# A change to a kernel

A Trainium2 kernel in raw Bass. Each change is traced through the code before it is run; then its result is given, and at the end why.

## The inputs

The reference program's inputs, by name, type and shape:

~~~text
x: float32 [64, 32, 256]
ctx_1024: float32 [64, 257, 256]
L0_xattn_Wq: float32 [256, 256]
L0_xattn_bq: float32 [256]
L0_xattn_Aq: float32 [8, 256]
L0_xattn_Bq: float32 [256, 8]
L0_xattn_Wk: float32 [256, 256]
L0_xattn_bk: float32 [256]
L0_xattn_Ak: float32 [8, 256]
L0_xattn_Bk: float32 [256, 8]
L0_xattn_Wv: float32 [256, 256]
L0_xattn_bv: float32 [256]
L0_xattn_Av: float32 [8, 256]
L0_xattn_Bv: float32 [256, 8]
L0_xattn_Wo: float32 [256, 256]
L0_xattn_bo: float32 [256]
L0_xattn_Ao: float32 [8, 256]
L0_xattn_Bo: float32 [256, 8]
L0_attn_ln1_g: float32 [256]
L0_attn_ln1_b: float32 [256]
L0_attn_ln2_g: float32 [256]
L0_attn_ln2_b: float32 [256]
L0_attn_tm_mu_k: float32 [256]
L0_attn_tm_mu_v: float32 [256]
L0_attn_tm_mu_r: float32 [256]
L0_attn_time_decay: float32 [256]
L0_attn_time_first: float32 [256]
L0_attn_Wk: float32 [256, 256]
L0_attn_Wv: float32 [256, 256]
L0_attn_Wr: float32 [256, 256]
L0_attn_Wo: float32 [256, 256]
L0_attn_router_w: float32 [256, 8]
L0_attn_cm_mu_k: float32 [8, 256]
L0_attn_cm_mu_r: float32 [8, 256]
L0_attn_eWk: float32 [8, 256, 512]
L0_attn_eWv: float32 [8, 512, 256]
L0_attn_eWr: float32 [8, 256, 256]
L0_ffn_w1s: float32 [256, 1024]
L0_ffn_w2s: float32 [256, 1024]
L0_ffn_w3s: float32 [1024, 256]
L0_ffn_W1: float32 [8, 256, 1024]
L0_ffn_W2: float32 [8, 256, 1024]
L0_ffn_W3: float32 [8, 1024, 256]
L0_ffn_Wg: float32 [256, 8]
~~~

## The kernel

This version passes the check below. Parts that the changes do not touch are left out, as marked.

~~~python
from contextlib import ExitStack
import concourse.bass as bass
from concourse import mybir
P = 128
F32 = mybir.dt.float32
BF16 = mybir.dt.bfloat16
I32 = mybir.dt.int32
U32 = mybir.dt.uint32
ALU = mybir.AluOpType
ACT = mybir.ActivationFunctionType
AX = mybir.AxisListType.X
EPS = 1e-5
# ... lines 13 to 16 left out
class Step:
    def __init__(self, trip, offset, ring):
        self.trip, self.offset, self.ring = trip, offset, ring
# ... lines 20 to 22 left out
    def back(self, k, count):
        s = Step(self.trip, self.offset - k, self.ring)
        return s if not isinstance(s.n, int) or 0 <= s.n < count else None
# ... lines 26 to 34 left out
def need(eng, sem, value):
    if not isinstance(value, int) or value > 0:
        eng.wait_ge(sem, value)
EARLY = 2 + 2 + 2 * 256
LATE = 2 * 8 + 6 + 12 + 32 + 2 * 256
def perceiver_block(nc, x_in, ctx_n, ctx_t, w_att, lora, early_in, late_in, w_mix,
                    w_moe, w1s, w2s, w3s, W1, W2, W3, Wg, out):
    BATCH, S, D = x_in.shape
    KD = D // P
    G = BATCH * S // P
# ... lines 45 to 48 left out
    R = lora.shape[0]
    E = Wg.shape[1]
    FK = (w_moe.shape[1] // E - KD * D) // (2 * KD)
# ... lines 52 to 54 left out
    TOK = BATCH * S
# ... lines 56 to 60 left out
    with cx, nc.allow_non_contiguous_dma(reason="per-channel vectors, one element a partition"):
        def sb(name, shape, dt=F32, where=cx):
            return where.enter_context(nc.sbuf_tensor(name, shape, dt))
        def sem(name):
            return cx.enter_context(nc.semaphore(name))
        banks = [cx.enter_context(nc.psum_tensor(f"bank{i}", [P, 512], F32)) for i in range(8)]
        def live(n):
            return n if 0 <= n < G else None
# ... lines 69 to 73 left out
        eps_pow = sb("eps_pow", [P, 1])
        x1 = sb("x1", [P, G, D])
        a_x2 = sb("a_x2", [P, G, D])
        xz = sb("xz", [P, G, D])
        iota_e = sb("iota_e", [P, E])
        tile_lo = sb("tile_lo", [P, G])
        NT1 = (2 * TOK - E) // P + E
# ... lines 81 to 87 left out
        before_m = sb("before_m", [P, P], BF16)
        ones_m = sb("ones_m", [P, P], BF16)
# ... lines 90 to 110 left out
        e_room = sb("e_room", [P, KD])
        e_top = sb("e_top", [P, 1])
        r_low = sb("r_low", [P, 1])
# ... lines 114 to 120 stand in the diff
        st3, mv3, rs3 = (sb(n, [P, 2, w]) for n, w in (("st3", 6), ("mv3", 2), ("rs3", 3)))
        CAP_T = TOK // P
        T_ROWS = (E * CAP_T + E) * P
        logits = sb("logits", [P, G, E])
        top = sb("top", [P, G, 8])
        top_at = sb("top_at", [P, 2, 8], U32)
        hot = sb("hot", [P, G, 2, E])
        listed = sb("listed", [P, G, 2], U32)
# ... lines 129 to 137 stand in the diff
        n_tiles, t_end, tile_w = sb("n_tiles", [P, E]), sb("t_end", [P, E]), sb("tile_w", [P, E])
        full_a, end_a, start_a = (sb(n, [P, E]) for n in ("full_a", "end_a", "start_a"))
        taken_a, lim_a = sb("taken_a", [P, E + 1]), sb("lim_a", [P, E])
# ... lines 141 to 150 left out
        class Carve:
            def __init__(self, arena, size, at=0):
                self.arena, self.size, self.at = arena, size, at
            def take(self, *shape):
# ... lines 155 to 157 left out
                lo, self.at = self.at, self.at + n
                assert self.at <= self.size, (self.at, self.size)
                flat = self.arena[:, lo:self.at]
# ... lines 161 to 163 left out
                return flat.rearrange(f"p ({names}) -> p {names}", **{"abcd"[i]: d for i, d in enumerate(shape)})
# ... lines 165 to 168 left out
        KEY_F, VAL_F = BG * KD * KW, BG * TC * D + D
# ... lines 170 to 173 left out
        hn, v_own, o_nat = (in_a.take(2, D) for _ in range(3))
# ... lines 175 to 193 left out
        ewr_sb = xz[:].rearrange("p c d -> p (c d)").rearrange("p (e k) -> p e k", e=E)
# ... lines 195 to 209 left out
        tab_e = nc.dram_tensor("tab_e", [T_ROWS, 2], I32).ap()
# ... lines 211 to 213 left out
            return one_sems[-1]
        def sems1(names):
# ... lines 216 to 221 stand in the diff
        po_id, dv_set, pe_lora, wneg_done, po_mix = sems1("po_id dv_set pe_lora wneg_done po_mix")
# ... lines 223 to 229 stand in the diff
        pe_z, pe_k, pe_vv, pe_r, pe_x, pe_e, pe_l, pe_rank, pe_tot = sems1(
            "pe_z pe_k pe_vv pe_r pe_x pe_e pe_l pe_rank pe_tot")
        ac_zin, ac_xn, ac_eb, ac_e, ac_er, ac_z3, ac_zT, ac_lg = sems1(
            "ac_zin ac_xn ac_eb ac_e ac_er ac_z3 ac_zT ac_lg")
        dv_dk, dv_aa, dv_ev, dv_den2, dv_rw, dv_x2, dv_mv, dv_mask, dv_prod, dv_slot, dv_map = sems1(
            "dv_dk dv_aa dv_ev dv_den2 dv_rw dv_x2 dv_mv dv_mask dv_prod dv_slot dv_map")
        po_set, po_num, po_v3, po_p3, po_r3, po_eg, po_ei, po_sum, po_tab = sems1(
            "po_set po_num po_v3 po_p3 po_r3 po_eg po_ei po_sum po_tab")
        m_pa, m_pr, m_ph, m_py, m_ap, m_asig, m_arelu, m_awk = sems1("m_pa m_pr m_ph m_py m_ap m_asig m_arelu m_awk")
        m_dd, m_dx, m_dsq, m_dy, m_mu, m_gap = sems1("m_dd m_dx m_dsq m_dy m_mu m_gap")
# ... lines 240 to 242 left out
        m_x12, dv_map_a, dv_cnt_a, pe_tot_a, po_tab_a = sems1("m_x12 dv_map_a dv_cnt_a pe_tot_a po_tab_a")
        rt_consts = sem("rt_consts")
        ld_s = sem("ld_s")
        bT, bQR, bS, bPL, bWV, bXO, bK, bVV = banks
# ... lines 247 to 251 left out
        CUT = 8
        TA = 9
        assert 2 * CUT - E + 1 >= TA
# ... lines 255 to 258 left out
        def upto(sem_of, eng, n):
            if n > 0:
                eng.wait_ge(sem_of, min(n, G))
# ... lines 262 to 271 left out
        def moe_pick(sp, tiles):
            for n in tiles:
                mapped(sp, n)
                if n == 0:
                    sp.wait_ge(po_tab_a, 2 * 16 * CUT)
                if n == TA:
                    sp.wait_ge(po_tab, 2 * 16 * (G - CUT))
                at = sp.value_load(place1[0:1, n:n + 1], min_val=0, max_val=T_ROWS // P - 1)
                sp.dma_start(pick[:, n], tab_e[bass.ds(at * P, P), :]).then_inc(picked_by(n)[0], 16)
        def moe_pool(pool):
            def gather(n):
                mapped(pool, n)
                if n in (0, TA):
                    for i in range(EI):
                        pool.wait_ge(ei_out[i], OUT_PER * len(range(i, G if n else CUT, EI)))
# ... lines 287 to 293 left out
                rows = (CUT if n < TA else G) * BG * SP1 - 1
# ... lines 295 to 377 left out
        def moe_scalar(act):
# ... lines 379 to 401 left out
            def step(m):
# ... lines 403 to 410 left out
                if m == TA + 1:
                    act.wait_ge(m_gap, 1)
                    for k in range(2):
                        nc.scalar.activation(gate[:, k], lead[:], ACT.Sigmoid, scale=1.0 - 2.0 * k)
            return step
        def moe_vector(dve):
            def row_numbers():
                def spread(o, v):
                    nc.vector.tensor_tensor(hot_moved, hot[:].rearrange("p g k e -> p (g k) e"),
                                            v.unsqueeze(1).to_broadcast([P, 2 * G, E]), ALU.mult)
# ... lines 421 to 425 left out
                nc.vector.scalar_tensor_tensor(moved_a[:], iota_e[:], -float(CAP_T), start_a[:], ALU.mult, ALU.add)
                dve.drain()
                nc.vector.scalar_tensor_tensor(moved[:], iota_e[:], -float(CAP_T), moved[:], ALU.mult, ALU.add)
                nc.vector.tensor_scalar(lim_a[:], iota_e[:], float(TOK), None, ALU.mult)
                dve.drain()
                nc.vector.tensor_scalar(moved[:], moved[:], float(TA), None, ALU.add)
                nc.vector.scalar_tensor_tensor(lim_a[:], taken_a[:, 0:E], float(P), lim_a[:], ALU.mult, ALU.add)
# ... lines 433 to 440 left out
                at = listed[:].rearrange("p g k -> p (g k)")
# ... lines 442 to 447 left out
                nc.vector.scalar_tensor_tensor(slot1[:].rearrange("p k g -> p g k"),
                                               moved_k[:].rearrange("p (g k) -> p g k", k=2), float(P), listed[:],
                                               ALU.mult, ALU.add)
            def mixed(n):
# ... lines 452 to 456 left out
                for i, o in enumerate((xk, xr)):
# ... lines 458 to 482 left out
        def mix_sync(sp):
            def load_x(i):
                lo, hi = X_PARTS[i]
                sp.dma_start(xz[:, lo:hi], x_nat[:, lo:hi]).then_inc(ld_x[i], 16)
# ... lines 487 to 494 left out
            load_x(0)
            sp.dma_start(w_T.rearrange("p i k o -> p (i k o)"), w_att).then_inc(ld_w, 16)
            load_keys(0)
            load_x(1)
            load_keys(1)
            sp.dma_start(late[:], late_in).then_inc(ld_y, 16)
            sp.dma_start(t_w[:].rearrange("p i k o -> p (i k o)"), w_mix).then_inc(ld_y, 16)
            load_keys(2)
# ... lines 503 to 512 stand in the diff
                    sp.dma_start(tab_e.rearrange("(p f) o -> p (f o)", p=P), zero_tab[:]).then_inc(zero_tab_out, 16)
                if g is not None:
# ... lines 515 to 520 left out
            for i, w in enumerate((w1s, w2s)):
# ... lines 522 to 525 left out
        def mix_pool(pool):
            nc.gpsimd.memset(ident[:], 0.0)
            nc.gpsimd.memset(eps_pow[:], -0.5)
# ... lines 529 to 547 left out
            def routing_constants():
                nc.gpsimd.memset(ones_m[:], 1.0)
                nc.gpsimd.memset(before_m[:], 1.0)
                nc.gpsimd.memset(earlier[:, 0], 0.0)
                nc.gpsimd.memset(ones_e[:], 1.0)
                pool.drain()
                nc.gpsimd.affine_select(out=before_m[:], in_=before_m[:], compare_op=ALU.is_gt, fill=0.0, base=0,
                                        pattern=[[1, P]], channel_multiplier=-1)
                nc.gpsimd.iota(iota_e[:], [[1, E]], base=0, channel_multiplier=0, allow_small_or_imprecise_dtypes=True)
# ... lines 557 to 564 left out
                pool.wait_ge(pe_lora, 4)
                for t in xn:
                    nc.gpsimd.memset(t[:, :, :, 0:1], 0.0)
# ... lines 568 to 582 stand in the diff
                need(pool, ac_a, n - 1)
                nc.gpsimd.tensor_scalar(r[:, 0:1], v, EPS, None, ALU.add).then_inc(po_v1, 1)
                pool.wait_ge(po_v1, n + 1)
                nc.gpsimd.tensor_tensor(r[:, 1:2], r[:, 0:1], eps_pow[:], ALU.pow).then_inc(po_r1, 1)
                pool.wait_ge(po_r1, n + 1)
                nc.gpsimd.tensor_scalar(r[:, 4:5], mv1[:, n % 2, 0:1], -1.0, r[:, 1:2], ALU.mult, ALU.mult).then_inc(po_m1, 1)
                nc.gpsimd.tensor_scalar(r[:, 2:3], v, r[:, 1:2], r[:, 1:2], ALU.mult, ALU.mult).then_inc(po_s1, 1)
                pool.wait_ge(po_s1, n + 1)
                nc.gpsimd.tensor_scalar(r[:, 3:4], r[:, 2:3], EPS, None, ALU.add).then_inc(po_t1, 1)
                pool.wait_ge(po_t1, n + 1)
                nc.gpsimd.tensor_tensor(rs_2[:, n:n + 1], r[:, 3:4], eps_pow[:], ALU.pow).then_inc(po_r2, 1)
            def with_bias(n):
                pool.wait_ge(ac_hn, n + 1)
                nc.gpsimd.tensor_tensor(xz[:, n], xz[:, n], bo_b, ALU.add).then_inc(po_xb, 1)
            def rstd3(n):
# ... lines 598 to 600 left out
                nc.gpsimd.tensor_scalar(r[:, 0:1], mv3[:, n % 2, 1:2], EPS, None, ALU.add).then_inc(po_v3, 1)
                pool.wait_ge(po_v3, n + 1)
                nc.gpsimd.tensor_tensor(r[:, 1:2], r[:, 0:1], eps_pow[:], ALU.pow).then_inc(po_p3, 1)
# ... lines 604 to 608 left out
            def normed(n):
                pool.wait_ge(ac_z3, n + 1)
                need(pool, ei_out[n % EI], n // EI * OUT_PER)
# ... lines 612 to 653 stand in the diff
                    routing_constants()
                if s == MOE_AT - 2:
# ... lines 656 to 663 left out
        def mix_tensor(pe):
# ... lines 665 to 671 left out
            def hidden_T(n):
                pe.wait_ge(ac_hn, n + 1)
# ... lines 674 to 679 left out
                for k in range(KD):
                    last = nc.tensor.transpose(bT[:, k * P:(k + 1) * P], hn[:, n % 2, k * P:(k + 1) * P], ident[:])
                last.then_inc(pe_h, 1)
            def out_T(n):
                pe.wait_ge(dv_o, n + 1)
                upto(ac_h, pe, n + 3)
# ... lines 686 to 689 left out
            def turned(n):
                pe.wait_ge(ac_zin, n + 1)
                need(pe, ac_xn, n)
                upto(ac_ot, pe, n + LAG - 1)
# ... lines 694 to 697 left out
            def normed_T(n):
                pe.wait_ge(ac_z3, n + 1)
                need(pe, ac_zT, n)
                upto(ac_xn, pe, n + 5)
# ... lines 702 to 723 left out
            def receptance(n):
                need(pe, ac_er, n)
                upto(ac_q, pe, n + LAG + 2)
# ... lines 727 to 747 left out
            def router(n):
                pe.wait_ge(ac_zT, n + 1)
                need(pe, ac_lg, n)
                upto(ac_pt, pe, n + LAG + 4)
# ... lines 752 to 755 left out
            def project_att(n):
                pe.wait_ge(ac_ot, n + 1)
                need(pe, dv_x1, n)
                upto(dv_v, pe, n + 2)
# ... lines 760 to 770 left out
            def project_mix(n):
                pe.wait_ge(dv_rw, n + 1)
                need(pe, dv_x2, n)
                upto(dv_o, pe, n + LAG + 2)
# ... lines 775 to 790 left out
                last.then_inc(pe_o, 1)
            def keys(n):
# ... lines 793 to 815 stand in the diff
            moe = moe_tensor(pe)
            hidden_T(0)
            for s in range(STEPS):
                a, b, c = live(s), live(s - 1), live(s - 2)
                z, k, x, g, h = (live(s - LAG - i) for i in (0, 1, 3, 4, 5))
# ... lines 821 to 831 left out
                    query_key(a)
                if c is not None:
# ... lines 834 to 841 stand in the diff
                    own_value(a)
                    scores(a)
# ... lines 844 to 846 left out
                if live(s + 1) is not None:
# ... lines 848 to 856 left out
        def mix_scalar(act):
# ... lines 858 to 865 left out
            def load_over_keys(i):
                lo, hi = i * KEY_F, (i + 1) * KEY_F
                act.dma_start(arena_a[:, lo:hi], w_moe[:, lo:hi]).then_inc(ld_moe_k, 16)
            def load_over_values(i):
                lo, hi = N3 * KEY_F + i * VAL_F, N3 * KEY_F + (i + 1) * VAL_F
                act.dma_start(arena_a[:, lo:hi], w_moe[:, lo:hi]).then_inc(ld_moe_v if i else ld_moe_k, 16)
            def load_rest():
                lo, hi = N3 * (KEY_F + VAL_F), 2 * E * KD * FK
                act.dma_start(arena_a[:, lo:hi], w_moe[:, lo:hi]).then_inc(ld_moe_v, 16)
            def load_over_x(lo, hi):
                n = 2 * E * KD * FK
                act.wait_ge(dv_x1, 2 * hi)
# ... lines 878 to 887 stand in the diff
                                     scale=rs1[:, n % 2, 1:2]).then_inc(ac_a, 1)
            def hidden(n):
# ... lines 890 to 892 left out
            def query_key(n):
# ... lines 894 to 896 left out
                for k in range(KD):
                    nc.scalar.activation(qT[:, n % 2, k], bQR[:, k * P:(k + 1) * P], ACT.Identity, bias=bq_c[:, k:k + 1])
                    last = nc.scalar.activation(kT[n % N3][:, :, k, TL:KW],
                                                of_seq(bQR[:, (KD + k) * P:(KD + k + 1) * P]),
                                                ACT.Identity, bias=bk_c[:, k:k + 1])
                last.then_inc(ac_q, 1)
            def softmax(n):
# ... lines 904 to 907 left out
                nc.scalar.activation(prob[:, n % 2], bS[:, 0:KW], ACT.Exp, bias=snm[:, n % 2],
                                     scale=float(D) ** -0.5, accum_out=ssum[:, n % 3]).then_inc(ac_exp, 1)
# ... lines 910 to 923 left out
            def copy_in(n):
                act.wait_ge(ac_a, n + 1)
                act.wait_ge(po_r2, n + 1)
# ... lines 927 to 929 left out
                nc.scalar.activation(z_in[:, n % 2], a_x2[:, n], ACT.Copy, scale=rs_2[:, n:n + 1]).then_inc(ac_zin, 1)
            def norm_out(n):
# ... lines 932 to 934 left out
                nc.scalar.activation(z3[:, n % 2], a_x2[:, n], ACT.Identity, bias=rs3[:, n % 2, 2:3],
                                     scale=rs3[:, n % 2, 1:2]).then_inc(ac_z3, 1)
            def norm_T(n):
                act.wait_ge(pe_e, n + 1)
                need(act, pe_l, n - 1)
                for k in range(KD):
                    last = nc.scalar.activation(zT3[:, n % 2, k], bT[:, k * P:(k + 1) * P], ACT.Identity,
                                                bias=b2_c[:, k:k + 1], scale=g2_c[:, k:k + 1])
                last.then_inc(ac_zT, 1)
            def scaled_in(n):
# ... lines 945 to 948 left out
                for k in range(KD):
                    last = nc.scalar.activation(xn[n % 2][:, k, :, 1:SP1], of_seq(bT[:, k * P:(k + 1) * P]),
                                                ACT.Identity, bias=b1[:, k:k + 1], scale=g1[:, k:k + 1])
                last.then_inc(ac_xn, 1)
            def exponents(n):
                act.wait_ge(dv_dk, n + 1)
                need(act, dv_aa, n - 1)
                nc.scalar.activation(e1b[:, n % 2], dk[:, n % 2], ACT.Relu)
                nc.scalar.activation(e2b[:, n % 2], dk[:, n % 2], ACT.Relu, scale=-1.0)
                act.drain()
                nc.scalar.activation(e1b[:, n % 2], e1b[:, n % 2], ACT.Exp, scale=-1.0)
                nc.scalar.activation(e2b[:, n % 2], e2b[:, n % 2], ACT.Exp, scale=-1.0).then_inc(ac_eb, 1)
                need(act, dv_den2, n - 1)
                for k in range(KD):
                    nc.scalar.activation(e_in[:, n % 2, k * P:(k + 1) * P], dk[:, n % 2, k * P:(k + 1) * P],
                                         ACT.Relu, bias=e_room[:, k:k + 1], scale=-1.0)
                act.drain()
                nc.scalar.activation(e_in[:, n % 2], e_in[:, n % 2], ACT.Exp, bias=e_top[:], scale=-1.0).then_inc(ac_e, 1)
            def gate_exp(n):
                act.wait_ge(pe_r, n + 1)
                need(act, dv_den2, n - 1)
                nc.scalar.activation(er[:, n % 2], bQR[:, 0:D], ACT.Relu, bias=r_low[:])
                act.drain()
                nc.scalar.activation(er[:, n % 2], er[:, n % 2], ACT.Exp, bias=r_low[:], scale=-1.0).then_inc(ac_er, 1)
# ... lines 973 to 979 left out
            for s in range(STEPS):
                a, b, c = live(s), live(s - 1), live(s - 2)
                z, k, g = (live(s - LAG - i) for i in (0, 1, 4))
# ... lines 983 to 992 left out
                if live(s + 1) is not None:
# ... lines 994 to 1002 left out
                if live(s - LAG + 1) is not None:
# ... lines 1004 to 1006 left out
                if live(s + 1) is not None:
# ... lines 1008 to 1026 left out
                if s == G + 2:
                    load_over_x(6, E)
                    load_rest()
# ... lines 1030 to 1041 stand in the diff
                nc.vector.tensor_tensor(v_own[:, n % 2], bWV[:, 0:D], bv_b, ALU.add).then_inc(dv_v, 1)
            def largest_score(n):
                dve.wait_ge(pe_s, n + 1)
                nc.vector.reduce_max(smx[:, n % 2], bS[:, 0:KW], AX)
                dve.drain()
                nc.vector.tensor_scalar(snm[:, n % 2], smx[:, n % 2], -float(D) ** -0.5, None, ALU.mult).then_inc(dv_max, 1)
# ... lines 1048 to 1055 left out
            def residual_att(n):
                dve.wait_ge(pe_w, n + 1)
                dve.wait_ge(po_xb, n + 1)
                nc.vector.scalar_tensor_tensor(x1[:, n], bWV[:, 0:D], srec[:, n % 2], xz[:, n],
                                               ALU.mult, ALU.add).then_inc(dv_x1, 1)
            def stats1(n):
                nc.vector.bn_stats(st1[:, n % 2], x1[:, n])
            def moments1(n):
                nc.vector.bn_aggr(mv1[:, n % 2], st1[:, n % 2]).then_inc(dv_st1, 1)
# ... lines 1065 to 1077 left out
            def running_max(n):
                dve.wait_ge(pe_k, n + 1)
                nc.vector.tensor_tensor_scan(pp[:, n % 2], bK[:, 0:D], w_tab[:].rearrange("p k t -> p (k t)"),
                                             NEG, ALU.max, ALU.add)
            def key_rise(n):
                need(dve, ac_e, n - 1)
                nc.vector.tensor_tensor(of_seq(dk[:, n % 2])[:, :, 1:S], of_seq(bK[:, 0:D])[:, :, 1:S],
                                        of_seq(pp[:, n % 2])[:, :, 0:S - 1], ALU.subtract).then_inc(dv_dk, 1)
# ... lines 1086 to 1113 left out
            def stats3(n):
                nc.vector.bn_stats(st3[:, n % 2], a_x2[:, n])
            def moments3(n):
                need(dve, po_r3, n - 1)
                nc.vector.bn_aggr(mv3[:, n % 2], st3[:, n % 2]).then_inc(dv_mv, 1)
            def largest(n):
                dve.wait_ge(ac_lg, n + 1)
# ... lines 1121 to 1141 stand in the diff
                nc.vector.tensor_tensor(cmp_eg, bK[:, D + E:D + 2 * E].unsqueeze(2).to_broadcast([P, E, G]),
                                        tile_hi[:].unsqueeze(1).to_broadcast([P, E, G]), ALU.is_ge).then_inc(dv_cnt_a, 1)
                dve.drain()
# ... lines 1145 to 1148 left out
                nc.vector.tensor_tensor(cmp_te[:, 0:TA], end_a[:].unsqueeze(1).to_broadcast([P, TA, E]),
                                        iota_t[:, 0:TA].unsqueeze(2).to_broadcast([P, TA, E]), ALU.is_le)
# ... lines 1151 to 1153 left out
                nc.vector.tensor_scalar(lim_a[:], start_a[:], float(TA), None, ALU.min)
                dve.drain()
                nc.vector.tensor_scalar(expert1[:, 0:TA], te_f[:, 0:TA], float(E - 1), None, ALU.min)
                nc.vector.tensor_tensor(cmp_te[:, 0:TA], cmp_te[:, 0:TA],
                                        full_a[:].unsqueeze(1).to_broadcast([P, TA, E]), ALU.mult)
                nc.vector.scalar_tensor_tensor(te_f[:, 0:TA], te_f[:, 0:TA], float(CAP_T), iota_t[:, 0:TA],
# ... lines 1160 to 1162 left out
                nc.vector.scalar_tensor_tensor(taken_a[:, 0:E], end_a[:], float(TA), lim_a[:], ALU.min, ALU.subtract)
                dve.drain()
                nc.vector.tensor_tensor(place1[:, 0:TA], te_f[:, 0:TA], tb_f[:, 0:TA], ALU.subtract).then_inc(dv_map_a, 1)
            def tile_map():
                left = NT1 - TA
                dve.wait_ge(pe_tot, 1)
                nc.vector.tensor_tensor(cmp_eg, bK[:, 0:E].unsqueeze(2).to_broadcast([P, E, G]),
                                        tile_lo[:].unsqueeze(1).to_broadcast([P, E, G]), ALU.is_gt)
# ... lines 1171 to 1178 left out
                nc.vector.tensor_tensor(cmp_te[:, 0:left], t_end[:].unsqueeze(1).to_broadcast([P, left, E]),
                                        iota_t[:, 0:left].unsqueeze(2).to_broadcast([P, left, E]), ALU.is_le)
# ... lines 1181 to 1183 left out
                nc.vector.tensor_scalar(expert1[:, TA:NT1], te_f[:, 0:left], float(E - 1), None, ALU.min)
                nc.vector.tensor_tensor(cmp_te[:, 0:left], cmp_te[:, 0:left],
                                        tile_w[:].unsqueeze(1).to_broadcast([P, left, E]), ALU.mult)
                nc.vector.scalar_tensor_tensor(te_f[:, 0:left], te_f[:, 0:left], float(CAP_T), iota_t[:, 0:left],
                                               ALU.mult, ALU.add)
                dve.drain()
                nc.vector.reduce_sum(tb_f[:, 0:left], cmp_te[:, 0:left], AX)
                dve.drain()
                nc.vector.scalar_tensor_tensor(place1[:, TA:NT1], te_f[:, 0:left], taken_a[:, 0:1], tb_f[:, 0:left],
# ... lines 1193 to 1200 stand in the diff
                w = w_T[:, i].rearrange("p k o -> p (k o)")
                nc.vector.scalar_tensor_tensor(w, lora_bank[i][:], LORA_SCALE, w, ALU.mult, ALU.add).then_inc(dv_set, 1)
# ... lines 1203 to 1219 stand in the diff
                    value_sum(w)
                dve.drain()
                if h is not None:
                    largest_at(h)
                if w is not None:
# ... lines 1225 to 1237 stand in the diff
                    residual_mix(x)
                if w is not None:
# ... lines 1240 to 1247 left out
                dve.drain()
                if x is not None:
# ... lines 1250 to 1267 stand in the diff
                    change(z)
                if w is not None:
# ... lines 1270 to 1274 left out
                    mixed(z)
                if h == CUT:
# ... lines 1277 to 1282 stand in the diff
                    moe(s - MOE_AT)
            for m in range(STEPS - MOE_AT, MSTEPS):
# ... lines 1285 to 1303 left out
        def routing(tag, choices, tiles, scores_in, softmax, table, tile_expert, slot_of, weights, pool_work=None, unit=None):
            with ExitStack() as rs:
# ... lines 1306 to 1312 left out
                hot = rb("hot", [P, choices, G, E])
                mask = rb("mask", [P, G, E], BF16)
# ... lines 1315 to 1328 left out
                s_mask, s_cnt, s_hot, s_tab = (sem(tag + n) for n in ("mask", "cnt", "hot", "tab"))
                if softmax:
                    s_sub, s_exp = sem(tag + "sub"), sem(tag + "exp")
                with nc.Block() as block:
# ... lines 1333 to 1344 left out
                    def _(pe):
                        pe.wait_ge(s_mask, 1)
                        m = mask[:].rearrange("p c e -> p (c e)")
                        nc.tensor.matmul(bC[:, 0:G * E], before_m[:], m, start=True, stop=True)
                        nc.tensor.matmul(bC[:, G * E:2 * G * E], ones_m[:], m, start=True, stop=True).then_inc(s_cnt, 1)
# ... lines 1350 to 1361 left out
                    def _(dve):
# ... lines 1363 to 1367 left out
                        def over_e(v):
                            return v.unsqueeze(2).to_broadcast([P, G, E])
                        def over_g(v):
                            return v.unsqueeze(2).to_broadcast([P, E, G])
# ... lines 1372 to 1393 left out
                        tt(hot[:].rearrange("p k g e -> p (k g) e"),
                           iota_e[:].unsqueeze(1).to_broadcast([P, choices * G, E]),
                           at_f[:].rearrange("p k g -> p (k g)").unsqueeze(2).to_broadcast([P, choices * G, E]), ALU.is_equal)
                        if choices == 2:
                            nc.vector.tensor_tensor(mask[:], hot[:, 0], hot[:, 1], ALU.add).then_inc(s_mask, 1)
                        else:
                            nc.vector.tensor_copy(mask[:], hot[:, 0]).then_inc(s_mask, 1)
# ... lines 1401 to 1405 left out
                        tt(cmp_eg[:], over_g(run_ec[:, :, G - 1]), tile_lo[:].unsqueeze(1).to_broadcast([P, E, G]), ALU.is_gt)
# ... lines 1407 to 1409 left out
                        step(nc.vector.tensor_scalar(base[:], base[:], float(P), None, ALU.mult))
# ... lines 1411 to 1414 left out
                        tt(cmp_te[:], t_end[:].unsqueeze(1).to_broadcast([P, tiles, E]),
                           tile_id.unsqueeze(2).to_broadcast([P, tiles, E]), ALU.is_le)
# ... lines 1417 to 1461 left out
        class Geglu:
# ... lines 1463 to 1495 left out
            def add_shared(self, dve, u, parity, chunk):
                dve.wait_ge(self.pe_y, u + 1)
                nc.vector.tensor_tensor(xz[:, chunk], bY[parity][:, 0:D], xz[:, chunk], ALU.add).then_inc(self.dv_y, 1)
        with ExitStack() as cs:
# ... lines 1500 to 1512 left out
            with nc.Block() as block:
# ... lines 1514 to 1522 left out
                def _(pool):
                    def body(s):
# ... lines 1525 to 1533 left out
                        if b:
                            pool.wait_ge(dv_var, b.n + 1)
                            nc.gpsimd.tensor_tensor(rs4[:, b.slot], var4[:, b.slot], eps_pow[:], ALU.pow).then_inc(po_r, 1)
# ... lines 1537 to 1573 left out
                def _(dve):
                    def body(s):
                        a, b, u, v = s.back(0, G), s.back(1, G), s.back(1, SHARED_C), s.back(3, SHARED_C)
                        if a:
# ... lines 1578 to 1581 left out
                            nc.vector.scalar_tensor_tensor(xz[:, a.n], yb2[:, a.slot], gate[:, 1, bass.ds(a.n, 1)],
                                                           xz[:, a.n], ALU.mult, ALU.add).then_inc(dv_x, 1)
# ... lines 1584 to 1589 left out
                            nc.vector.tensor_scalar(var4[:, a.slot], mv4[:, a.slot, 1:2], EPS, None, ALU.add).then_inc(dv_var, 1)
# ... lines 1591 to 1606 left out
        with ExitStack() as fs:
# ... lines 1608 to 1636 left out
            with nc.Block() as block:
                @block.sync
                def _(sp):
# ... lines 1640 to 1660 left out
                    for c in range(G):
                        sp.wait_ge(e_sum, c + 1)
                        sp.dma_start(out_nat[c], xz[:, c]).then_inc(e_out, 16)
# ... lines 1664 to 1740 left out
                def _(dve):
# ... lines 1742 to 1750 left out
                    def finish(chunks):
                        dve.drain()
                        for c in chunks:
                            dve.wait_ge(got_g[c % NG], (c // NG + 1) * 16)
                            nc.vector.tensor_tensor(xz[:, c], xz[:, c], yg[:, c], ALU.add).then_inc(e_sum, 1)
# ... lines 1756 to 1774 left out
    D = x.shape[2]
    G = x.shape[0] * x.shape[1] // P
# ... lines 1777 to 1785 left out
    main, last = by_chunk[:, :, :T], by_chunk[:, :, T]
# ... lines 1787 to 1789 left out
    order = main.transpose(0, 1, 3, 2, 4).reshape(G, BG, T, D)
    order = np.concatenate([order, last[:, :, None]], axis=2)
# ... lines 1792 to 1827 left out
~~~

## The check

Each version is built for the chip and then run in the instruction-level simulator with its race detector on. The run must end, and the outputs must be finite and agree with the reference within bounds. A version can fail by a data race, a semaphore race, a deadlock, NaN or inf, wrong values, a read of memory that it has not written, or a refusal by the build. The simulator fills memory that was never written with NaN and refuses most reads of bytes that still belong to an earlier tile.

## Change 1, to the kernel above

~~~diff
--- before.py
+++ after.py
@@ -114,7 +114,8 @@
         zero_rows = sb("zero_rows", [BATCH, D])
         w_tab = sb("w_tab", [P, KD, P])
         rs_2 = sb("rs_2", [P, G])
-        st0, mv0, rs0 = (sb(n, [P, 2, w]) for n, w in (("st0", 6), ("mv0", 2), ("rs0", 3)))
+        st0, mv0 = sb("st0", [P, 4, 6]), sb("mv0", [P, G, 2])
+        rs0 = sb("rs0", [P, 3, G])
         st1, mv1, rs1 = (sb(n, [P, 2, w]) for n, w in (("st1", 6), ("mv1", 2), ("rs1", 5)))
         smx, snm, srec = (sb(n, [P, 2, 1]) for n in ("smx", "snm", "srec"))
         ssum = sb("ssum", [P, 3, 1])
@@ -129,9 +130,9 @@
         moved, moved_a = sb("moved", [P, E]), sb("moved_a", [P, E])
         moved_k, late_k, lim_k = (sb(n, [P, 2 * G]) for n in ("moved_k", "late_k", "lim_k"))
         mask = sb("mask", [P, 2, E], BF16)
-        earlier = sb("earlier", [P, 2, E], BF16)
-        hot_rank = sb("hot_rank", [P, 2, E])
-        rank = sb("rank", [P, 2])
+        earlier = sb("earlier", [P, 3, E], BF16)
+        hot_rank = sb("hot_rank", [P, 2, 2, E])
+        rank = sb("rank", [P, 2, 2])
         token = sb("token", [P, G, 2], I32)
         zero_tab = sb("zero_tab", [P, T_ROWS // P * 2], I32)
         lead = sb("lead", [P, G])
@@ -216,6 +217,7 @@
             return (sem1(n) for n in names.split())
         ld_w, ld_e, ld_lora, ld_y = sems1("ld_w ld_e ld_lora ld_y")
         X_PARTS = ((0, 1), (1, 4), (4, 8), (8, 12), (12, 16))
+        STATS_AT = {2: 2, 4: 3, 5: 4}
         ld_x = [sem1(f"ld_x{i}") for i in range(len(X_PARTS))]
         ld_kt = [sem1(f"ld_kt{i}") for i in range(N3)]
         ld_ctx = [sem1(f"ld_ctx{i}") for i in range(N3)]
@@ -223,7 +225,7 @@
         pe_h, pe_q, pe_v, pe_s, pe_pt, pe_o, pe_ot, pe_w = sems1("pe_h pe_q pe_v pe_s pe_pt pe_o pe_ot pe_w")
         dv_st0, dv_xm, dv_v, dv_max, dv_o, dv_x1, dv_st1 = sems1("dv_st0 dv_xm dv_v dv_max dv_o dv_x1 dv_st1")
         ac_hn, ac_a, ac_h, ac_q, ac_exp, ac_pt, ac_ot = sems1("ac_hn ac_a ac_h ac_q ac_exp ac_pt ac_ot")
-        po_v0, po_p0, po_r0, po_v1, po_r1, po_m1, po_s1, po_t1, po_r2, po_xb = sems1("po_v0 po_p0 po_r0 po_v1 po_r1 po_m1 po_s1 po_t1 po_r2 po_xb")
+        po_v0, po_p0, po_n0, po_r0, po_v1, po_r1, po_m1, po_s1, po_t1, po_r2, po_xb = sems1("po_v0 po_p0 po_n0 po_r0 po_v1 po_r1 po_m1 po_s1 po_t1 po_r2 po_xb")
         ld_moe_r, ld_moe_k, ld_moe_v = sems1("ld_moe_r ld_moe_k ld_moe_v")
         ei_out = [sem1(f"ei_out{i}") for i in range(EI)]
         zero_out, zero_tab_out = sems1("zero_out zero_tab_out")
@@ -503,10 +505,10 @@
             load_x(2)
             for s in range(STEPS):
                 n, g = s + N3, live(s - LAG - 4)
-                if n in (5, 8):
-                    load_x(3 if n == 5 else 4)
                 if n < G:
                     load_keys(n)
+                if s in (2, 3):
+                    load_x(s + 1)
                 if s == 2:
                     sp.wait_ge(po_mix, 1)
                     sp.dma_start(seqs_e[:, 0], zero_rows[:]).then_inc(zero_out, 16)
@@ -568,15 +570,17 @@
                 nc.gpsimd.memset(dk.rearrange("p r (q s) -> p (r q) s", s=S)[:, :, 0:1], -NEG)
                 nc.gpsimd.memset(bb[:, 0:1], 0.0)
                 nc.gpsimd.memset(aa[:, :, 0:1], 0.0).then_inc(po_set, 1)
-            def rstd0(n):
-                r = rs0[:, n % 2]
-                pool.wait_ge(dv_st0, n + 1)
-                need(pool, ac_hn, n - 1)
-                nc.gpsimd.tensor_scalar(r[:, 0:1], mv0[:, n % 2, 1:2], EPS, None, ALU.add).then_inc(po_v0, 1)
-                pool.wait_ge(po_v0, n + 1)
-                nc.gpsimd.tensor_tensor(r[:, 1:2], r[:, 0:1], eps_pow[:], ALU.pow).then_inc(po_p0, 1)
-                pool.wait_ge(po_p0, n + 1)
-                nc.gpsimd.tensor_scalar(r[:, 2:3], mv0[:, n % 2, 0:1], -1.0, r[:, 1:2], ALU.mult, ALU.mult).then_inc(po_r0, 1)
+            def rstd0(i):
+                lo, hi = X_PARTS[i]
+                v, r, m = (rs0[:, j, lo:hi] for j in range(3))
+                pool.wait_ge(dv_st0, i + 1)
+                nc.gpsimd.tensor_scalar(v, mv0[:, lo:hi, 1], EPS, None, ALU.add).then_inc(po_v0, 1)
+                pool.wait_ge(po_v0, i + 1)
+                nc.gpsimd.tensor_tensor(r, v, eps_pow[:].to_broadcast([P, hi - lo]), ALU.pow).then_inc(po_p0, 1)
+                pool.wait_ge(po_p0, i + 1)
+                nc.gpsimd.tensor_scalar(m, mv0[:, lo:hi, 0], -1.0, None, ALU.mult).then_inc(po_n0, 1)
+                pool.wait_ge(po_n0, i + 1)
+                nc.gpsimd.tensor_tensor(m, m, r, ALU.mult).then_inc(po_r0, 1)
             def rstd1(n):
                 v, r = mv1[:, n % 2, 1:2], rs1[:, n % 2]
                 pool.wait_ge(dv_st1, n + 1)
@@ -612,42 +616,49 @@
                 nc.gpsimd.tensor_tensor(ei[:, n % EI], z3[:, n % 2], g2, ALU.mult).then_inc(po_eg, 1)
                 pool.wait_ge(po_eg, n + 1)
                 nc.gpsimd.tensor_tensor(ei[:, n % EI], ei[:, n % EI], b2, ALU.add).then_inc(po_ei, 1)
-            def count(n):
-                pool.wait_ge(dv_mask, n + 1)
-                need(pool, pe_rank, n)
-                need(pool, po_sum, n)
-                if n > CUT:
+            def count(q):
+                pool.wait_ge(dv_mask, q + 1)
+                need(pool, pe_rank, q)
+                if q > CUT // 2:
                     pool.wait_ge(pe_tot_a, 1)
-                nc.gpsimd.tensor_tensor(earlier[:, (n + 1) % 2], earlier[:, n % 2], mask[:, n % 2], ALU.add).then_inc(po_sum, 1)
+                nc.gpsimd.tensor_tensor(earlier[:, 2], earlier[:, q % 2], mask[:, 0], ALU.add).then_inc(po_sum, 1)
+                pool.wait_ge(po_sum, 2 * q + 1)
+                nc.gpsimd.tensor_tensor(earlier[:, (q + 1) % 2], earlier[:, 2], mask[:, 1], ALU.add).then_inc(po_sum, 1)
             def list_tokens(n):
                 if n == 0:
                     pool.wait_ge(zero_tab_out, 16)
-                pool.wait_ge(dv_slot, n + 1)
+                pool.wait_ge(dv_slot, n // 2 + 1)
                 for k in range(2):
                     nc.gpsimd.indirect_dma_start(out=tab_e[:, :],
                                                  out_offset=bass.IndirectOffsetOnAxis(ap=listed[:, n, k:k + 1], axis=0),
                                                  in_=token[:, n], in_offset=None).then_inc(po_tab_a if n < CUT else po_tab, 16)
+            def listed_at(i):
+                at_once = (CUT - 1, G - 1)
+                return [n for n in (i - 1, i) if n >= 0 and (n == i) == (n in at_once and i % 2 == 1)]
             gather, moe = moe_pool(pool)
             rstd0(0)
             for s in range(STEPS):
                 a, c = live(s), live(s - 2)
                 w, x, g, h, i = (live(s - LAG - k) for k in (2, 3, 4, 5, 6))
-                if live(s + 1) is not None:
-                    rstd0(s + 1)
+                if s == 0:
+                    rstd0(1)
                 if w is not None:
                     numerator(w)
                 if i is not None:
-                    list_tokens(i)
+                    for n in listed_at(i):
+                        list_tokens(n)
                 if g is not None:
                     normed(g)
-                if h is not None:
-                    count(h)
+                if h is not None and h % 2:
+                    count(h // 2)
                 if a is not None:
                     with_bias(a)
                 if x is not None:
                     rstd3(x)
                 if c is not None:
                     rstd1(c)
+                if s in STATS_AT:
+                    rstd0(STATS_AT[s])
                 if s == 1:
                     time_mix_constants()
                 if s == 2:
@@ -793,23 +804,29 @@
                 if n == 0:
                     pe.wait_ge(ld_y, 16 * 2)
                 need(pe, dv_dk, n)
-                need(pe, dv_prod, n - 4)
+                need(pe, dv_prod, (n - 4) // 2)
                 if n >= CUT + 5:
                     pe.wait_ge(dv_cnt_a, 1)
                 product(n, 0, bK).then_inc(pe_k, 1)
-            def ranks(n):
-                pe.wait_ge(dv_mask, n + 1)
-                need(pe, po_sum, n)
-                need(pe, dv_prod, n)
-                upto(dv_dk, pe, n + 5)
-                if n == CUT:
-                    nc.tensor.matmul(bK[:, D + E:D + 2 * E], ones_m[:], earlier[:, n % 2], start=True, stop=True).then_inc(pe_tot_a, 1)
-                nc.tensor.matmul(bK[:, D:D + E], before_m[:], mask[:, n % 2], start=True, stop=False)
-                nc.tensor.matmul(bK[:, D:D + E], ones_m[:], earlier[:, n % 2], start=False, stop=True).then_inc(pe_rank, 1)
+            def ranks(q):
+                pe.wait_ge(dv_mask, q + 1)
+                need(pe, po_sum, 2 * q)
+                need(pe, dv_prod, q)
+                upto(dv_dk, pe, 2 * q + 6)
+                two, odd = bK[:, D:D + 2 * E], bK[:, D + E:D + 2 * E]
+                nc.tensor.matmul(two, before_m[:], mask[:].rearrange("p c e -> p (c e)"), start=True, stop=False)
+                nc.tensor.matmul(bK[:, D:D + E], ones_m[:], earlier[:, q % 2], start=False, stop=False)
+                nc.tensor.matmul(odd, ones_m[:], earlier[:, q % 2], start=False, stop=False)
+                nc.tensor.matmul(odd, ones_m[:], mask[:, 0], start=False, stop=True).then_inc(pe_rank, 1)
+            def totals_a():
+                need(pe, po_sum, CUT)
+                need(pe, dv_prod, CUT // 2)
+                upto(dv_dk, pe, CUT + 5)
+                nc.tensor.matmul(bK[:, D + E:D + 2 * E], ones_m[:], earlier[:, CUT // 2 % 2], start=True, stop=True).then_inc(pe_tot_a, 1)
             def totals():
                 pe.wait_ge(po_sum, G)
-                pe.wait_ge(dv_prod, G)
-                nc.tensor.matmul(bK[:, 0:E], ones_m[:], earlier[:, G % 2], start=True, stop=True).then_inc(pe_tot, 1)
+                pe.wait_ge(dv_prod, G // 2)
+                nc.tensor.matmul(bK[:, 0:E], ones_m[:], earlier[:, G // 2 % 2], start=True, stop=True).then_inc(pe_tot, 1)
             def values(n):
                 need(pe, dv_ev, n)
                 product(n, 1, bVV).then_inc(pe_vv, 1)
@@ -834,8 +851,10 @@
                     project_att(c)
                 if g is not None:
                     normed_T(g)
-                if h is not None:
-                    ranks(h)
+                if h == CUT:
+                    totals_a()
+                if h is not None and h % 2:
+                    ranks(h // 2)
                 if b is not None:
                     attended(b)
                 if a is not None:
@@ -878,10 +897,10 @@
                 act.dma_start(ewr_sb[:, lo:hi].rearrange("p e k -> p (e k)"),
                               w_moe[:, n + lo * KD * D:n + hi * KD * D]).then_inc(ld_moe_r, 16)
             def normed(n):
-                act.wait_ge(po_r0, n + 1)
+                act.wait_ge(po_r0, 1 + [i for i, (lo, hi) in enumerate(X_PARTS) if lo <= n < hi][0])
                 need(act, pe_h, n - 1)
-                nc.scalar.activation(hn[:, n % 2], xz[:, n], ACT.Identity, bias=rs0[:, n % 2, 2:3],
-                                     scale=rs0[:, n % 2, 1:2]).then_inc(ac_hn, 1)
+                nc.scalar.activation(hn[:, n % 2], xz[:, n], ACT.Identity, bias=rs0[:, 2, n:n + 1],
+                                     scale=rs0[:, 1, n:n + 1]).then_inc(ac_hn, 1)
             def normed1(n):
                 act.wait_ge(po_m1, n + 1)
                 nc.scalar.activation(a_x2[:, n], x1[:, n], ACT.Identity, bias=rs1[:, n % 2, 4:5],
@@ -1030,12 +1049,15 @@
             for m in range(STEPS - MOE_AT, MSTEPS):
                 moe(m)
         def mix_vector(dve):
-            def stats0(n):
-                part = [i for i, (lo, hi) in enumerate(X_PARTS) if lo <= n < hi][0]
-                dve.wait_ge(ld_x[part], 16)
-                nc.vector.bn_stats(st0[:, n % 2], xz[:, n])
-            def moments0(n):
-                nc.vector.bn_aggr(mv0[:, n % 2], st0[:, n % 2]).then_inc(dv_st0, 1)
+            def stats0(i):
+                lo, hi = X_PARTS[i]
+                dve.wait_ge(ld_x[i], 16)
+                for n in range(lo, hi):
+                    nc.vector.bn_stats(st0[:, n % 4], xz[:, n])
+                dve.drain()
+                for n in range(lo, hi):
+                    last = nc.vector.bn_aggr(mv0[:, n], st0[:, n % 4])
+                last.then_inc(dv_st0, 1)
             def own_value(n):
                 dve.wait_ge(pe_v, n + 1)
                 need(dve, pe_o, n - 1)
@@ -1121,21 +1143,23 @@
                 nc.vector.max(top[:, n], logits[:, n])
             def largest_at(n):
                 nc.vector.max_index(top_at[:, n % 2], top[:, n], logits[:, n])
-            def one_hot(n):
-                nc.vector.tensor_tensor(hot[:, n], iota_e[:].unsqueeze(1).to_broadcast([P, 2, E]),
-                                        top_at[:, n % 2, 0:2].unsqueeze(2).to_broadcast([P, 2, E]), ALU.is_equal)
-            def both(n):
-                need(dve, pe_rank, n - 1)
-                need(dve, po_sum, n - 1)
-                nc.vector.tensor_tensor(mask[:, n % 2], hot[:, n, 0], hot[:, n, 1], ALU.add).then_inc(dv_mask, 1)
-            def own_rank(n):
-                dve.wait_ge(pe_rank, n + 1)
-                nc.vector.tensor_tensor(hot_rank[:], hot[:, n], bK[:, D:D + E].unsqueeze(1).to_broadcast([P, 2, E]),
+            def one_hot(q):
+                nc.vector.tensor_tensor(hot[:, 2 * q:2 * q + 2], iota_e[:].unsqueeze(1).unsqueeze(1).to_broadcast([P, 2, 2, E]),
+                                        top_at[:, :, 0:2].unsqueeze(3).to_broadcast([P, 2, 2, E]), ALU.is_equal)
+            def both(q):
+                need(dve, pe_rank, q)
+                need(dve, po_sum, 2 * q)
+                two = hot[:, 2 * q:2 * q + 2]
+                nc.vector.tensor_tensor(mask[:], two[:, :, 0], two[:, :, 1], ALU.add).then_inc(dv_mask, 1)
+            def own_rank(q):
+                dve.wait_ge(pe_rank, q + 1)
+                ranks = bK[:, D:D + 2 * E].rearrange("p (c e) -> p c e", e=E)
+                nc.vector.tensor_tensor(hot_rank[:], hot[:, 2 * q:2 * q + 2], ranks.unsqueeze(2).to_broadcast([P, 2, 2, E]),
                                         ALU.mult).then_inc(dv_prod, 1)
-            def sum_rank(n):
+            def sum_rank():
                 nc.vector.reduce_sum(rank[:], hot_rank[:], AX)
-            def slots(n):
-                nc.vector.scalar_tensor_tensor(listed[:, n], top_at[:, n % 2, 0:2], float(TOK), rank[:],
+            def slots(q):
+                nc.vector.scalar_tensor_tensor(listed[:, 2 * q:2 * q + 2], top_at[:, :, 0:2], float(TOK), rank[:],
                                                ALU.mult, ALU.add).then_inc(dv_slot, 1)
             def tile_map_a():
                 dve.wait_ge(pe_tot_a, 1)
@@ -1193,8 +1217,6 @@
                                                ALU.add, ALU.add).then_inc(dv_map, 1)
             nc.vector.memset(bPL[:, TC * P:3 * P], 0.0).then_inc(dv_set, 1)
             stats0(0)
-            dve.drain()
-            moments0(0)
             dve.wait_ge(ld_w, 16)
             for i in range(4):
                 dve.wait_ge(pe_lora, i + 1)
@@ -1203,17 +1225,16 @@
             dve.wait_ge(ld_e, 16)
             moe = moe_vector(dve)
             for s in range(STEPS):
-                a, b, c, t = live(s), live(s - 1), live(s - 2), live(s + 1)
+                a, b, c = live(s), live(s - 1), live(s - 2)
+                if s == 0:
+                    stats0(1)
                 z, k, w, x, h = (live(s - LAG - i) for i in (0, 1, 2, 3, 5))
+                q = h // 2 if h is not None and h % 2 else None
                 if w is not None:
                     decayed(w)
-                if t is not None:
-                    stats0(t)
                 dve.drain()
                 if w is not None:
                     weight_sum(w)
-                if t is not None:
-                    moments0(t)
                 if h is not None:
                     largest(h)
                 if w is not None:
@@ -1225,13 +1246,13 @@
                     new_value(w)
                     denominator(w)
                 dve.drain()
-                if h is not None:
-                    one_hot(h)
+                if q is not None:
+                    one_hot(q)
                 if k is not None:
                     running_max(k)
                 dve.drain()
-                if h is not None:
-                    both(h)
+                if q is not None:
+                    both(q)
                 if k is not None:
                     key_rise(k)
                 if x is not None:
@@ -1250,18 +1271,18 @@
                     moments3(x)
                 if c is not None:
                     residual_att(c)
-                if h is not None:
-                    own_rank(h)
+                if q is not None:
+                    own_rank(q)
                 dve.drain()
                 if c is not None:
                     stats1(c)
-                if h is not None:
-                    sum_rank(h)
+                if q is not None:
+                    sum_rank()
                 dve.drain()
                 if c is not None:
                     moments1(c)
-                if h is not None:
-                    slots(h)
+                if q is not None:
+                    slots(q)
                 if b is not None:
                     attended(b)
                 if z is not None:
@@ -1277,6 +1298,8 @@
                     tile_map_a()
                 if a is not None:
                     largest_score(a)
+                if s in STATS_AT:
+                    stats0(STATS_AT[s])
                 if s == STEPS - 1:
                     tile_map()
                 if s >= MOE_AT:
~~~

### Trace

1. The diff in order.
 - Buffers: `st0` becomes [P,4,6], `mv0` [P,G,2], `rs0` [P,3,G]; `earlier` gains a third slot; `hot_rank` is [P,2,2,E], `rank` [P,2,2].
 - `STATS_AT` and semaphore `po_n0` are new.
 - sync: `load_x(3)` and `load_x(4)` move to s=2 and s=3.
 - pool: `rstd0` works on an X part; `count(q)` works on a pair; `list_tokens` waits on `dv_slot` by pairs; `listed_at` picks tiles.
 - tensor: `keys` waits `dv_prod` by pairs; `ranks(q)`, `totals_a`, `totals` in bank bK.
 - scalar: `normed` indexes `rs0` by tile.
 - vector: `stats0` by part; `one_hot`, `both`, `own_rank`, `sum_rank`, `slots` by pair.

2. Statistics. `X_PARTS` gives G = 16. Part 0 uses `st0` slot 0, part 1 slots 1, 2, 3, parts 2 to 4 slots 0 to 3, so no part repeats a slot. `dve.drain()` stands between `bn_stats` and `bn_aggr`, and the step loop has drains before a slot's next use. `last.then_inc(dv_st0, 1)` counts parts, and `pool.wait_ge(dv_st0, i + 1)` agrees. Inside `rstd0`, each result has its wait: v by `po_v0`, r by `po_p0`, m by `po_n0`. `normed(4)` waits for `po_r0` 3, made by part 2 at the end of s=2; part 3 comes at s=4 and part 4 at s=5, ahead of tiles 8 and 12. Closes.

3. Can the moved loads deadlock? `load_x(3)` is issued at sync step 2 and `stats0(3)` waits for it at vector step 4; `load_x(4)` at sync step 3, waited for at vector step 5. `load_keys` has its waits in left-out lines, but both loads are issued earlier than under the old n = 5 and 8 only if N3 is small; the printed order still puts them ahead of their readers by two steps. `with_bias(n)` overwrites `xz[:, n]` only after `ac_hn`, which follows `po_r0` and so the statistics read. No cycle shows.

4. `ranks(q)` at h = 2q+1. The first matmul writes `bK[:, D:D+2E]` with start=True; three more add `earlier` to each half and `mask[:, 0]` to the odd half. By the Trainium skill's PSUM page the first clears the bank's written bits and sets those of its columns, so the rest accumulate; the stop flag has no effect. Even rank = before·mask0 + ones·earlier, odd rank = before·mask1 + ones·earlier + ones·mask0. The values are right.

5. Collisions in bK. `upto(dv_dk, pe, 2 * q + 6)` is the old n+5 at n = 2q+1. `keys(n)` must follow the pairs read before its step: pairs with 2q+1 <= n-5, of which there are (n-4)//2, the count waited for. At n=6 that is 1, at n=15 it is 5. `totals_a` at h=8 waits `dv_prod` 4, `dv_dk` 13 and `po_sum` 8: all of pairs 0 to 3. Would `ranks(4)` overwrite the total before `tile_map_a` reads it? It waits for `dv_dk` 14, which needs `keys(13)`, and that waits `if n >= CUT + 5: pe.wait_ge(dv_cnt_a, 1)`. Closed by that line.

6. The pool's running count. `count(q)` drops `need(pool, po_sum, n)`. Is the read of `earlier[:, q % 2]` ordered after the previous write? `both(q)` waits `need(dve, po_sum, 2 * q)` before incrementing `dv_mask`, and the pool waits for `dv_mask` q+1, so it is ordered, and reuse of `earlier[:, 2]` too. The write to slot (q+1)%2 follows `pe_rank` q, the previous reader. q=5 would overwrite slot 0, read by `totals_a`, and waits `pe_tot_a`. The final slot is 8%2 = 0 with `po_sum` 16, as `totals` expects.

7. The vector pair. `mask` has one buffer; `both(q)` waits `pe_rank` q and `po_sum` 2q, so both readers are done. `top_at` holds tiles 2q and 2q+1 at the odd step, read by `slots(q)` before the next `largest_at`, with a drain between. The new patterns have at most three free dims; the skill's vector pages name three 3-D patterns for tensor_tensor. `own_rank` has one PSUM input only. Legal.

8. `listed_at(i)` by hand, at_once = (7, 15), rule `(n == i) == (n in at_once and i % 2 == 1)`.
 - i=0: n=0 gives True == False, nothing.
 - i=1: n=0 gives False == False, kept; n=1 dropped. [0].
 - i=6: [5].
 - i=7: n=6 kept; n=7 gives True == True, kept. [6, 7].
 - i=8: n=7: n == i is False; 7 is in at_once but 8 % 2 is 0, so the right side is False; False == False, kept. n=8 dropped. [7].
 - i=9: [8]. i=14: [13]. i=15: [14, 15].
 i=16 is not live, so 15 comes once. Tile 7 is listed twice.

9. Does slot readiness hold? At i=1, h=2, `dv_slot` 1 is met by `slots(0)` at h=1. At i=7, tiles 6 and 7 need `dv_slot` 4, from h=7. Closes; the counts of DMAs remain.

10. Increments of `po_tab_a`: n < CUT gives tiles 0 to 7 and 7 again, nine calls, each two DMAs of 16, so 288. `moe_pick` waits `sp.wait_ge(po_tab_a, 2 * 16 * CUT)` = 256, the full count earlier but now short of it. `po_tab` gets 8 to 15 once each, 256, equal to its wait.

11. Can the last two DMAs be issued before that wait passes? The pool issues them at i=8, one step after the first eight tiles, and their `dv_slot` wait is already met. Nothing printed makes the pool wait for `po_tab_a`, or holds the second listing until the sync engine has passed 256. The skill's DMA page says DMAs are not ordered in completion across the 16 engines and that increments of two in flight on one semaphore can fill a wait early. So 256 can be met with part of an original transfer still missing: different increments can meet the wait.

12. The repeated scatter also writes the same `tab_e` rows with the same tokens, unordered against the first write and against the `pick` read. Values would not change, and the two scatters of each tile already go unordered against each other through `tab_e[:, :]`, so a report on the DRAM rows depends on how indirect addresses are tracked. The semaphore count does not depend on that.

13. Forecast: the pair arithmetic, banks and shapes hold. The fault is the doubled tile 7, certain on every schedule: 288 increments against a wait for 256. A semaphore race is likeliest; a DRAM data race on the same rows is second; a pass is possible if one queue's DMAs are taken as ordered.

Verdict before the run: it fails with a semaphore race (chance of passing: 17 in 100).

### Result

The version failed with a data race.

~~~text
RaceCondition: Single-core race (core 0)
WRITE(tab_e) without proper synchronization with prior op WRITE(tab_e) that updates po_tab_a to 240, but this WRITE only waited on po_tab_a >= 0. Both are SDMA packets (numbered per (queue, engine) ring, over the whole run, in the order their producers registered them): prior is packet #14 on SWDGE queue 0 (qPoolDynamic) engine 0; current is packet #16 on SWDGE queue 0 (qPoolDynamic) engine 0: same ring (engine 0), but no packet from #14 up to (not including) #16 carries DMB or WB, and a bit on the later packet itself orders nothing before it. Remedy: DMB or WB on the earlier packet (or one be [cut]
Prior Instruction I-1300 :  PL DMACopy out=[dt.int32@tab_e_set:[[2, 17408], [1, 2]]] in=[dt.int32@token_set+14:[[32, 128], [1, 2]], dt.uint32@listed_set+14:[[32, 128], [1, 1]], R[Pool_last_index_1298]] queue=qPoolDynamic mode=Copy oob_is_err=True cce_op=AluOpType.bypass single_packet=False ant_dge_precooked=False  update:S[po_tab_a]+=16
Current Instruction I-1333 :  PL DMACopy out=[dt.int32@tab_e_set:[[2, 17408], [1, 2]]] in=[dt.int32@token_set+14:[[32, 128], [1, 2]], dt.uint32@listed_set+14:[[32, 128], [1, 1]], R[Pool_last_index_1331]] queue=qPoolDynamic mode=Copy oob_is_err=True cce_op=AluOpType.bypass single_packet=False ant_dge_precooked=False  update:S[po_tab_a]+=16
~~~

## Trying a fix

Step 8 found the doubled tile 7, and step 12 the repeated write reported here. Both DMAs use `listed_set+14`; 240 is tile 7's first scatter, k=0, and packet #16 is its repetition. The repair must list each tile once; the `i % 2` term in `listed_at` readmits tile 7. The remedy text is cut.

~~~diff
--- before.py
+++ after.py
@@ -635,5 +635,5 @@
             def listed_at(i):
                 at_once = (CUT - 1, G - 1)
-                return [n for n in (i - 1, i) if n >= 0 and (n == i) == (n in at_once and i % 2 == 1)]
+                return [n for n in (i - 1, i) if n >= 0 and (n == i) == (n in at_once)]
             gather, moe = moe_pool(pool)
             rstd0(0)
~~~

Now i=7 gives [6, 7], i=8 gives nothing, i=9 gives [8], and i=15 gives [14, 15]. Each tile comes once, so `po_tab_a` and `po_tab` both end at 256, the values `moe_pick` waits for. The `dv_slot` waits stay met by earlier steps. The patch brings no new buffer or wait. The remaining risk is a fault after the aborted point, in the last pairs, `totals` or the map. Chance of passing: 88 in 100.

The patched version passed the check.

By the code each tile is now listed once, and since the run ended, both waits for 256 were met; the patched version was not run on a chip. The patch cures the fault: the repeated DMAs are gone, with no wait added. It gives up nothing of the change, as tiles 7 and 15 are still listed in their own step. The loop `for n in listed_at(i)` could have skipped the repeat instead.

## Why change 1 failed

The deciding rule is in the message and on the Trainium skill's DMA page: sharing a ring does not order two writes. The message names a barrier bit on the earlier packet as a remedy; an order that a kernel's author can set is a wait on the first DMA's full count.

Before the change the pool called `list_tokens(i)` once for each live i, so no tile was scattered twice.

On a chip the two writes carry the same tokens, so that pair alone would leave the same bytes. The surplus increments could let `2 * 16 * CUT` pass early, which the DMA page warns of. Whether that bites is not run.

The trace in hindsight. Steps 8 and 10 found the doubled tile and the surplus count, but step 13 ranked the outcomes wrongly. Step 12 named the pair that was reported, and its remark that the two scatters of each tile go unordered against each other is true. What step 13 left out when it put the data race second is that only the repeat shares its rows with an earlier scatter: `slots` writes expert times `float(TOK)` plus the rank, meant to give each listing its own row, whereas the second `list_tokens(7)` reuses the same `listed[:, n, k:k + 1]` and so hits the same rows.

Step 11 had already cited the rule that DMAs are not ordered in completion across engines. Within one ring a later write is not ordered after an earlier write either, so step 13's allowance for a pass "if one queue's DMAs are taken as ordered" does not hold. That race arises when the pool issues i=8's DMA, whereas the semaphore fault needs the sync engine's wait. The run stopped at the former; the latter was never reported.

To carry over. When a rewritten schedule decides which scatters are issued, tabulate the list for every trip across the boundary tile. A scatter issued twice to the same rows with nothing that orders the two is a write race, and where the count waited for stays as it was, its increments are a surplus as well.
